# A change to a kernel

A Trainium2 kernel in raw Bass. Each change is traced through the code before it is run; then its result is given, and at the end why.

## The inputs

From the reference program:

~~~python
kernel_name = 'mk_macaron_d1_jaxref_r8_d97eaf'
_drawn_inputs = setup_inputs
def setup_inputs(seed: int=0):
    np.random.seed(seed)
    _w = jnp.asarray
    def _L0_attn_setup():
        import jax, jax.numpy as jnp
        import numpy as np
        HIDDEN = 128
        TILE = 128
        key = jax.random.key(seed)
        ks = jax.random.split(key, 9)
        B, S, D = (2, 512, HIDDEN)
        s = 1.0 / np.sqrt(D)
        return {'batch': jax.random.normal(ks[0], (B, S, D), jnp.float32), 'Wq': jax.random.normal(ks[1], (D, D), jnp.float32) * s, 'bq': jax.random.normal(ks[2], (D,), jnp.float32) * 0.01, 'Wk': jax.random.normal(ks[3], (D, D), jnp.float32) * s, 'bk': jax.random.normal(ks[4], (D,), jnp.float32) * 0.01, 'Wv': jax.random.normal(ks[5], (D, D), jnp.float32) * s, 'bv': jax.random.normal(ks[6], (D,), jnp.float32) * 0.01, 'Wo': jax.random.normal(ks[7], (D, D), jnp.float32) * s, 'bo': jax.random.normal(ks[8], (D,), jnp.float32) * 0.01}
    _L0_attn_in = _L0_attn_setup()
    def _L0_ffn_setup():
        import jax, jax.numpy as jnp
        import numpy as np
        TOP_K = 2
        E = 8
        D = 128
        F = 256
        B, S = (2, 128)
        key = jax.random.key(seed)
        ks = jax.random.split(key, 8)
        sc = 0.02
        return {'x_bsD': jax.random.normal(ks[0], (B, S, D), dtype=jnp.float32), 'router_DE': jax.random.normal(ks[1], (D, E), dtype=jnp.float32) * sc, 'w_in_shared_FD': jax.random.normal(ks[2], (F, D), dtype=jnp.float32) * sc, 'w_out_shared_DF': jax.random.normal(ks[3], (D, F), dtype=jnp.float32) * sc, 'w_swiglu_FD': jax.random.normal(ks[4], (F, D), dtype=jnp.float32) * sc, 'w_in_eDF': jax.random.normal(ks[5], (E, D, F), dtype=jnp.float32) * sc, 'w_swiglu_eDF': jax.random.normal(ks[6], (E, D, F), dtype=jnp.float32) * sc, 'w_out_eFD': jax.random.normal(ks[7], (E, F, D), dtype=jnp.float32) * sc}
    _L0_ffn_in = _L0_ffn_setup()
    _d = {'L0_attn_batch': _L0_attn_in['batch'], 'L0_attn_Wq': _L0_attn_in['Wq'], 'L0_attn_bq': _L0_attn_in['bq'], 'L0_attn_Wk': _L0_attn_in['Wk'], 'L0_attn_bk': _L0_attn_in['bk'], 'L0_attn_Wv': _L0_attn_in['Wv'], 'L0_attn_bv': _L0_attn_in['bv'], 'L0_attn_Wo': _L0_attn_in['Wo'], 'L0_attn_bo': _L0_attn_in['bo'], 'L0_ffn_router_DE': _L0_ffn_in['router_DE'], 'L0_ffn_w_in_shared_FD': _L0_ffn_in['w_in_shared_FD'], 'L0_ffn_w_out_shared_DF': _L0_ffn_in['w_out_shared_DF'], 'L0_ffn_w_swiglu_FD': _L0_ffn_in['w_swiglu_FD'], 'L0_ffn_w_in_eDF': _L0_ffn_in['w_in_eDF'], 'L0_ffn_w_swiglu_eDF': _L0_ffn_in['w_swiglu_eDF'], 'L0_ffn_w_out_eFD': _L0_ffn_in['w_out_eFD']}
    _x0 = _d['L0_attn_batch']
    _d['L0_attn_batch'] = jax.random.normal(jax.random.fold_in(jax.random.key(seed), 1), (16, 512, 128), dtype=_x0.dtype)
    del _x0
    return _d
def setup_inputs(seed=0):
    import zlib
    import numpy as np
    out = dict(_drawn_inputs(seed))
    spreads = {}
    factors = {'L0_attn_bq': 8.0,
     'L0_attn_bk': 8.0,
     'L0_attn_bv': 5.242,
     'L0_attn_bo': 5.433,
     'L0_ffn_router_DE': 8.0,
     'L0_ffn_w_in_shared_FD': 6.836,
     'L0_ffn_w_out_shared_DF': 6.76,
     'L0_ffn_w_swiglu_FD': 6.826,
     'L0_ffn_w_in_eDF': 8.0,
     'L0_ffn_w_swiglu_eDF': 8.0,
     'L0_ffn_w_out_eFD': 8.0}
    for name, (base, spread) in spreads.items():
        noise = np.random.default_rng([zlib.crc32(name.encode()), seed]).standard_normal(out[name].shape)
        drawn = base * np.exp(spread * noise) if base else spread * noise
        out[name] = jnp.asarray(drawn.astype(out[name].dtype))
    for name, factor in factors.items():
        out[name] = (out[name] * factor).astype(out[name].dtype)
    return out
~~~

## The kernel

This version passes the check below. Parts that the changes do not touch are left out, as marked.

~~~python
from contextlib import ExitStack
import concourse.bass as bass
from concourse import mybir
F32 = mybir.dt.float32
F32R = mybir.dt.float32r
BF16 = mybir.dt.bfloat16
I32 = mybir.dt.int32
U32 = mybir.dt.uint32
ACT = mybir.ActivationFunctionType
ALU = mybir.AluOpType
AXX = mybir.AxisListType.X
P = 128
BT = 4
TOPK = 2
EPS = 1e-5
ds = bass.ds
class Steps:
    def __init__(self, eng, sem, n=0):
        self.eng, self.sem, self.base, self.n, self.last = eng, sem, 0, n, None
    def did(self, ins):
        ins.then_inc(self.sem, 1)
        self.n += 1
        self.last = None
        return ins
    def signals(self, ins, sem, count):
        ins.then_inc(sem, 1)
        self.last = sem, count
    def mark(self):
        return self.last or (self.sem, self.base + self.n)
    def settle(self):
        self.eng.wait_ge(*self.mark())
    def enter(self, turn, per_turn):
        self.before = self.base + self.n
        self.base, self.n = self.before + turn * per_turn, 0
    def leave(self, turns, per_turn):
        assert self.n == per_turn, f"steps in a turn of the loop: {self.n}, not {per_turn}"
        self.base, self.n = self.before + turns * per_turn, 0
# ... lines 38 to 40 left out
        self.live = not isinstance(i, int) or 0 <= i < total
def rolled(eng, total, ahead, behind, body, steps=None, per_turn=0, n=2, peel=2):
    first = -(-(behind + peel) // n) * n
    turns = (total - ahead - first) // n
    def peeled(i):
        body(lambda k: At(i + k, (i + k) % n, (i + k) // n, total))
    for i in range(-ahead, first):
        peeled(i)
    with eng.Fori(0, turns) as r:
        if steps:
            steps.enter(r, per_turn)
        for u in range(n):
            body(lambda k: At(first + r * n + (u + k), (first + u + k) % n, r + (first + u + k) // n, total))
        if steps:
            steps.leave(turns, per_turn)
    for i in range(first + turns * n, total + behind):
        peeled(i)
def due(count):
    return not isinstance(count, int) or count > 0
def macaron(nc, batch, wq, bq, wk, bk, wv, bv, wo, bo, router, w_in_sh, w_out_sh, w_sw_sh,
            w_in_e, w_sw_e, w_out_e, out):
    B, S, D = batch.shape
# ... lines 63 to 65 left out
    NB = T // BT
    W = BT * P
    G = S // P
# ... lines 69 to 85 left out
    with ExitStack() as ctx:
        def sb(name, shape, dt=F32):
            return ctx.enter_context(nc.sbuf_tensor(name, shape, dt))
# ... lines 89 to 92 left out
        bank = [ctx.enter_context(nc.psum_tensor(f"bank{i}", [P, 512], F32)) for i in range(8)]
        X = sb("X", [P, T, D])
# ... lines 95 to 109 left out
        one_row = sb("one_row", [1, P], F32R)
        ident = sb("ident", [P, P])
        before = sb("before", [P, P], BF16)
        ones = sb("ones", [P, P], BF16)
        expert_no = sb("expert_no", [P, E])
        region = sb("region", [P, E])
        dest = sb("dest", [P, TOPK, T], I32)
# ... lines 117 to 123 stand in the diff
        tile_i = sb("tile_i", [1, NT], I32)
        expert_of = sb("expert_of", [1, NT], I32)
        row_of = sb("row_of", [1, NT], I32)
        tcnt = sb("tcnt", [1, 4, E])
        tcnt_i = sb("tcnt_i", [1, 2, E], I32)
        tee = sb("tee", [1, E, E])
        tot_t = sb("tot_t", [1, 3, NT])
        XN = sb("XN", [P, 2, BT, D])
# ... lines 132 to 138 stand in the diff
        TOPI = sb("TOPI", [P, BT, 8], U32)
        TNH = sb("TNH", [P, 2, BT, TOPK])
        GATE = sb("GATE", [P, 2, BT, TOPK])
        HOT = sb("HOT", [P, BT, TOPK, E])
        HOTB = sb("HOTB", [P, BT, E], BF16)
        RANK = sb("RANK", [P, BT, E])
        PICK = sb("PICK", [P, BT, TOPK, E])
        POS = sb("POS", [P, 2, BT, TOPK], U32)
        PAY = sb("PAY", [P, 2, TOPK, BT, ROW])
        arena = sb("arena", [P, 3584])
        def view(at, *shape):
# ... lines 150 to 152 left out
            v = arena[:, at:at + size]
# ... lines 154 to 161 left out
        AN = view(0, BT, D)
# ... lines 163 to 185 left out
        k = dict((n, sem(n)) for n in (
# ... lines 187 to 190 left out
            "a_stats a_std a_normed a_turned a_copied q_made k_made v_made q_ready k_ready v_ready "
            "s_made m_ready probs_ready scaled t_even t_odd c_even c_odd av_made ot_ready proj_made updated "
            "carried_s carried_y kept_split r_stats r_std combined padded summed weights_high xt_high").split())
# ... lines 194 to 201 left out
        def pool_carry(pool, which, n):
            if due(n):
                pool.wait_ge(k[which], n)
            word = spare_p[:, 0:1] if which == "carried_s" else spare_p[:, 1:2]
            pool.tensor_tensor(word, spare_p[:, 2:3], spare_p[:, 2:3], ALU.add).then_inc(k[which], 1)
        def x_block(b):
            return X[:, ds(BT * b.i, BT), :] if not isinstance(b.i, int) else X[:, BT * b.i:BT * b.i + BT, :]
        def cut(buf, at, size):
            return buf[:, at:at + size] if isinstance(at, int) else buf[:, ds(at, size)]
        def tile_of(buf, t):
            return buf[:, t:t + 1, :] if isinstance(t, int) else buf[:, ds(t, 1), :]
        def chunk(ap, j):
            return ap[:, j * P:(j + 1) * P]
# ... lines 215 to 221 stand in the diff
            @block.sync
            def _(sp):
                for b in range(2):
                    sp.dma_start(X[:, BT * b:BT * b + BT, :], x_t[:, BT * b:BT * b + BT, :]).then_inc(x_loaded[b], 16)
                sp.wait_ge(k["consts"], 1)
                sp.dma_start(pairs[E * CAP:E * CAP + DUMMY * P, :].rearrange("(e p) r -> p e r", p=P),
                             pad_rows[:, :, :]).then_inc(k["pads_written"], 16)
# ... lines 229 to 245 left out
                act.dma_start(bq_s[:, :], bq.rearrange("(d a) -> d a", a=1)).then_inc(small, 16)
                act.dma_start(bk_s[:, :], bk.rearrange("(d a) -> d a", a=1)).then_inc(small, 16)
                act.dma_start(bias_row[:, 0, :], bv.rearrange("(a d) -> a d", a=1)).then_inc(small, 16)
                act.dma_start(bias_row[:, 1, :], bo.rearrange("(a d) -> a d", a=1)).then_inc(small, 16)
                act.wait_ge(small, 12 * 16)
                act.activation(bq_s[:, :], bq_s[:, :], ACT.Copy, scale=SCALE).then_inc(act_s, 1)
# ... lines 252 to 258 stand in the diff
                st.settle()
                st.did(pool.affine_select(out=ident[:, :], in_=ident[:, :], compare_op=ALU.not_equal, fill=1.0,
                                          base=0, pattern=[[-1, P]], channel_multiplier=1))
                st.did(pool.affine_select(out=before[:, :], in_=before[:, :], compare_op=ALU.is_gt, fill=0.0,
                                          base=0, pattern=[[1, P]], channel_multiplier=-1))
                st.did(pool.affine_select(out=upto[:, :, :], in_=upto[:, :, :], compare_op=ALU.is_ge, fill=0.0,
                                          base=0, pattern=[[1, E], [-1, E]], channel_multiplier=0))
                pool.tensor_copy(pad_rows[:, :, D:D + 1].bitcast(I32), ints[:, 0:E].unsqueeze(2)).then_inc(k["consts"], 1)
# ... lines 267 to 269 left out
                st.settle()
# ... lines 271 to 273 left out
                st.settle()
                st.did(pool.iota(ints[:, 0:E], pattern=[[CAP, E]], base=0, channel_multiplier=0))
                st.settle()
                st.did(pool.tensor_copy(region[:, :], ints[:, 0:E]))
                st.did(pool.tensor_copy(next_row[:, :], ints[:, 0:E]))
                st.settle()
                pool.wait_ge(k["pads_written"], 16)
                st.did(pool.iota(ints[:, 0:E], pattern=[[P, E]], base=PADS, channel_multiplier=1))
                st.settle()
                st.did(pool.tensor_copy(pad_rows[:, :, D:D + 1].bitcast(I32), ints[:, 0:E].unsqueeze(2)))
                st.settle()
            @block.tensor
            def _(pe):
                pe.wait_ge(k["small_loaded"], 12 * 16)
                pe.wait_ge(pool_s, 12)
                for c in range(4):
                    pe.transpose(chunk(bank[0], c), wst[:, c, :], ident[:, :])
                for n in range(4):
                    pe.transpose(chunk(bank[1], n), XN[:, 0, n, :], ident[:, :])
                for c in range(FC):
                    mm = pe.transpose(chunk(bank[2], c), wst[:, 4 + c, :], ident[:, :])
                mm.then_inc(k["prep_transposed"], 1)
            @block.vector
            def _(dve):
# ... lines 298 to 302 left out
                st.settle()
                st.did(dve.tensor_copy(SHH[:, :], SHT))
                dve.wait_ge(pool_s, 12)
                st.did(dve.tensor_copy(one_row[:, :], ones[0:1, :]))
                st.did(dve.tensor_copy(bias_parts[:, 0, :, :], bias_row[:, :, :]))
                st.settle()
# ... lines 309 to 311 left out
                st.settle()
                vec_at.append(st.n)
        def dve_table(dve, st, ffn):
            st.settle()
# ... lines 316 to 318 left out
            st.settle()
            st.did(dve.tensor_scalar(tcnt_i[:, 0, :], cnt, float(P - 1), None, ALU.add))
            st.settle()
            st.did(dve.tensor_scalar(tcnt_i[:, 1, :], tcnt_i[:, 0, :], 7, None, ALU.arith_shift_right))
            st.settle()
            st.did(dve.tensor_copy(tiles, tcnt_i[:, 1, :]))
            st.settle()
            st.did(dve.tensor_tensor(tee[:, :, :], upto[:, :, :], tiles.unsqueeze(1).to_broadcast([1, E, E]), ALU.mult))
            st.settle()
            st.did(dve.tensor_reduce(ends, tee[:, :, :], AXX, ALU.add))
            st.settle()
# ... lines 330 to 332 left out
            st.settle()
            ex, gone, row = tot_t[:, 0, :], tot_t[:, 1, :], tot_t[:, 2, :]
            st.did(dve.tensor_reduce(ex, tbl, AXX, ALU.add))
            st.settle()
            st.did(dve.tensor_tensor(tbl, tbl, tiles.unsqueeze(1).to_broadcast([1, NT, E]), ALU.mult))
            st.settle()
            st.did(dve.tensor_reduce(gone, tbl, AXX, ALU.add))
            st.did(dve.tensor_scalar(expert_of[:, :], ex, float(E - 1), None, ALU.min))
            st.settle()
            st.did(dve.tensor_tensor(row, tile_no[:, :], gone, ALU.subtract))
            st.did(dve.tensor_scalar(ex, ex, float(CAP), None, ALU.mult))
            st.settle()
            st.did(dve.scalar_tensor_tensor(out=row_of[:, :], in0=row, scalar=float(P), in1=ex,
                                            op0=ALU.mult, op1=ALU.add))
            st.signals(dve.tensor_copy(next_row[:, :], region[:, :]), k["table_done"], ffn + 1)
            st.settle()
        def sp_pad(sp, ffn):
# ... lines 350 to 352 left out
            for e in range(E):
                row = sp.snap(pads[e], min_val=e * CAP, max_val=e * CAP + N)
                sp.dma_start(pairs[ds(row, P), :], pad_rows[:, e, :]).then_inc(k["padded"], 16)
# ... lines 356 to 360 left out
        def pe_route(pe, b, done):
            n = done + b.i
            pe.wait_ge(k["normed"], n + 1)
            for j in range(BT):
                mm = pe.transpose(chunk(xt_bank(done), j), XN[:, b.buf, j, :], ident[:, :])
            mm.then_inc(k["xt_turned"], 1)
        def pe_score(pe, b, done):
            n = done + b.i
            pe.wait_ge(k["xt_copied"], n + 1)
            if done and due(n):
# ... lines 371 to 375 left out
        def pe_rank(pe, b, done):
# ... lines 377 to 379 left out
            pe.matmul(rk, before[:, :], hot, start=True, stop=False)
            for s in range(1, BT):
                pe.matmul(rk[:, s * E:], ones[:, :], hot[:, 0:(BT - s) * E], start=False, stop=(s == BT - 1))
            tot = bank[1][:, BT * E:(BT + 1) * E]
            for j in range(BT):
                mm = pe.matmul(tot, ones[:, :], hot[:, j * E:(j + 1) * E], start=(j == 0), stop=(j == BT - 1))
# ... lines 386 to 397 left out
        def act_payload(act, b, done):
            n = done + b.i
            act.wait_ge(k["gate_done"], n + 1)
            if due(BT * TOPK * 16 * (done // 2 + b.uses)):
                act.wait_ge(scattered[b.buf], BT * TOPK * 16 * (done // 2 + b.uses))
            for j in range(BT):
                ins = act.activation(PAY[:, b.buf, 1, j, 0:D], XN[:, b.buf, j, :], ACT.Copy,
                                     scale=GATE[:, b.buf, j, 1:2])
            ins.then_inc(k["pay1"], 1)
        def dve_moments(dve, st, b, which, sem_, count):
            dve.wait_ge(sem_, count)
            carry(dve, 1 + which)
            for j in range(BT):
                st.did(dve.bn_stats(ST[:, which, j, :], tile_of(X, BT * b.i + j).rearrange("p a d -> p (a d)")))
            return st.mark()
        def dve_mean_var(dve, st, b, which, after, name, done):
            dve.wait_ge(*after)
# ... lines 415 to 428 stand in the diff
                dve.wait_ge(k["pay1"], n - 1)
            for j in range(BT):
                t = BT * b.i + j
                ins = dve.tensor_scalar(XN[:, b.buf, j:j + 1, :], tile_of(X, t), MV[:, 1, j, 0:1],
                                        RST[:, 1, j:j + 1], ALU.subtract, ALU.mult)
            st.signals(ins, k["normed"], n + 1)
        def act_high(act, b):
            act.activation(XTH[:, b.buf, :], xt_bank(0)[:, :], ACT.Copy).then_inc(k["xt_high"], 1)
        def dve_low(dve, st, b):
            dve.wait_ge(k["xt_high"], b.i + 1)
            st.signals(dve.tensor_tensor(XTL[:, b.buf, :], XT32[:, b.buf, :], XTH[:, b.buf, :].bitcast(F32),
# ... lines 440 to 442 left out
        def dve_low_kept(dve, st, b):
            dve.wait_ge(k["xt_high"], NB + b.i + 1)
            st.signals(dve.tensor_tensor(XTL[:, b.buf, :], cut(XTR, W * b.i, W), XTH[:, b.buf, :].bitcast(F32),
                                         ALU.subtract), k["kept_split"], b.i + 1)
        def dve_top(dve, st, b, done):
# ... lines 448 to 450 left out
            st.settle()
            carry(dve)
            for j in range(BT):
                ins = dve.max(TOP[:, b.buf, j, :], SC[:, j, :])
            st.signals(ins, k["topped"], n + 1)
            st.settle()
# ... lines 457 to 459 left out
            st.settle()
# ... lines 461 to 464 left out
            st.settle()
            st.signals(dve.tensor_tensor(HOTB[:, :, :], HOT[:, :, 0, :], HOT[:, :, 1, :], ALU.add), k["picked"], n + 1)
        def dve_payload(dve, st, b, done):
            n = done + b.i
            dve.wait_ge(k["tanh_done"], n + 1)
            if due(BT * TOPK * 16 * (done // 2 + b.uses)):
                dve.wait_ge(scattered[b.buf], BT * TOPK * 16 * (done // 2 + b.uses))
            st.signals(dve.tensor_scalar(GATE[:, b.buf, :, :], TNH[:, b.buf, :, :], 0.5, 0.5, ALU.mult, ALU.add), k["gate_done"], n + 1)
            where = dest[:, :, BT * b.i:BT * b.i + BT] if isinstance(b.i, int) else dest[:, :, ds(BT * b.i, BT)]
            st.did(dve.tensor_copy(PAY[:, b.buf, :, :, D:D + 1].bitcast(I32), where.unsqueeze(3)))
            st.settle()
            for j in range(BT):
                ins = dve.tensor_scalar(PAY[:, b.buf, 0, j, 0:D], XN[:, b.buf, j, :],
                                               GATE[:, b.buf, j, 0:1], None, ALU.mult)
            st.signals(ins, k["pay0"], n + 1)
        def dve_place(dve, st, b, done):
            dve.wait_ge(k["ranked"], done + b.i + 1)
            st.did(dve.tensor_tensor(RANK[:, :, :], bank[1][:, 0:BT * E].rearrange("p (j e) -> p j e", e=E),
                                     next_row[:, :].unsqueeze(1).to_broadcast([P, BT, E]), ALU.add))
            st.settle()
            st.signals(dve.tensor_tensor(next_row[:, :], bank[1][:, BT * E:(BT + 1) * E], next_row[:, :], ALU.add), k["rank_read"], done + b.i + 1)
            st.did(dve.tensor_tensor(PICK[:, :, :, :], HOT[:, :, :, :],
                                     RANK[:, :, :].unsqueeze(2).to_broadcast([P, BT, TOPK, E]), ALU.mult))
            st.settle()
            with nc.allow_low_precision(reason="row numbers: whole, below 2^24"):
                st.signals(dve.tensor_reduce(POS[:, b.buf, :, :], PICK[:, :, :, :], AXX, ALU.add), k["placed"], done + b.i + 1)
        def pool_scatter(pool, b, done):
            n = done + b.i
            pool.wait_ge(k["pay0"], n + 1)
            pool.wait_ge(k["pay1"], n + 1)
            pool.wait_ge(k["placed"], n + 1)
            pool_carry(pool, "carried_s", n)
            for j in range(BT):
                for c in range(TOPK):
                    pool.indirect_dma_start(pairs, bass.IndirectOffsetOnAxis(ap=POS[:, b.buf, j, c:c + 1], axis=0),
                                            PAY[:, b.buf, c, j, :], None).then_inc(scattered[b.buf], 16)
        def pe_shared_up(pe, b, done):
# ... lines 502 to 504 left out
            for c in range(FC):
                if due(n):
# ... lines 507 to 514 left out
        def act_shared(act, b, done):
            n = done + b.i
            for c in range(FC):
                act.wait_ge(k[f"up{c}"], n + 1)
                act.activation(SSG[:, c, :], bank[2 + 2 * c][:, :], ACT.Silu).then_inc(k[f"silu{c}"], 1)
        def dve_shared_mul(dve, st, b, done):
            n = done + b.i
            for c in range(FC):
                dve.wait_ge(k[f"silu{c}"], n + 1)
                st.signals(dve.tensor_tensor(SHH_T[:, b.buf, c * W:(c + 1) * W], bank[3 + 2 * c][:, :], SSG[:, c, :], ALU.mult), k[f"hid{c}"], n + 1)
        def pe_shared_down(pe, b, done):
            n = done + b.i
            pe.wait_ge(k["hid1"], n + 1)
            if (done or isinstance(n, int)) and due(n):
# ... lines 529 to 534 left out
        def dve_shared_add(dve, st, b, done):
            dve.wait_ge(k["down"], done + b.i + 1)
            st.signals(dve.scalar_tensor_tensor(out=x_block(b), in0=bank[6][:, :].rearrange("p (j d) -> p j d", d=D),
                                            scalar=0.5, in1=x_block(b), op0=ALU.mult, op1=ALU.add), k["shared_added"], done + b.i + 1)
        with nc.Block() as block:
# ... lines 540 to 548 left out
            def _(dve):
                st = Steps(dve, vec, vec_at[0])
                def body(at):
                    ahead, new, b, c = at(2), at(1), at(0), at(-1)
                    if new.live:
                        rst = dve_rstd(dve, st, new, 1, "r_std", 0)
                    if new.live:
                        dve.wait_ge(*rst)
                        dve_norm(dve, st, new, 0)
                    if b.live:
                        dve_top(dve, st, b, 0)
                        dve_shared_mul(dve, st, b, 0)
                    if new.live:
                        dve_low(dve, st, new)
                    if ahead.live:
                        seen = dve_moments(dve, st, ahead, 1, x_loaded[ahead.buf], 16 * (ahead.uses + 1))
                    if b.live:
                        dve_payload(dve, st, b, 0)
                    if ahead.live:
                        dve_mean_var(dve, st, ahead, 1, seen, "r_stats", 0)
                    if b.live:
                        dve_place(dve, st, b, 0)
                    if c.live:
                        dve_shared_add(dve, st, c, 0)
                    if isinstance(b.i, int) and 0 <= b.i < PARTS:
                        dve.wait_ge(k["weights_high"], 1)
                        part = slice(b.i * E * 2 * F // PARTS, (b.i + 1) * E * 2 * F // PARTS)
                        st.did(dve.tensor_tensor(WEL[:, part], stage[:, part], WEH[:, part].bitcast(F32),
                                                 ALU.subtract))
                rolled(dve, NB, 2, 1, body, st, 2 * 14)
# ... lines 579 to 581 left out
            def _(act):
                def body(at):
                    ahead, new, b = at(2), at(1), at(0)
                    if b.live:
                        act_shared(act, b, 0)
                        act_gates(act, b, 0)
                    if new.live:
                        act_copy_xt(act, new, 0)
# ... lines 590 to 598 stand in the diff
                rolled(act, NB, 2, 0, body)
            @block.tensor
            def _(pe):
                def body(at):
                    new, b, c = at(1), at(0), at(-1)
                    if b.live:
                        pe_shared_up(pe, b, 0)
                    if new.live:
                        pe_route(pe, new, 0)
                    if c.live:
                        pe_shared_down(pe, c, 0)
                    if b.live:
                        pe_rank(pe, b, 0)
                    if new.live:
                        pe_score(pe, new, 0)
# ... lines 614 to 620 stand in the diff
            first = done == 0
            ffn = 0 if first else 1
            with nc.Block() as block:
                @block.vector
                def _(dve):
                    st = Steps(dve, vec, vec_at[0])
                    def body(at):
                        nx, t, od = at(2), at(0), at(-2)
                        if t.live:
                            dve.wait_ge(k["e_silu"], done + t.i + 1)
                            st.signals(dve.tensor_tensor(H[:, t.buf % 2, :], bank[2 + t.buf % 2][:, F:2 * F],
                                                     SG[:, t.buf % 2, :], ALU.mult), k["e_hid"], done + t.i + 1)
                        if od.live:
                            dve.wait_ge(k["e_down"], done + od.i + 1)
                            if due(16 * (done // SLOTS + od.uses)):
                                dve.wait_ge(y_sent[od.buf], 16 * (done // SLOTS + od.uses))
                            st.signals(dve.tensor_scalar(YO[:, od.buf, :], bank[6 + od.buf % 2][:, 0:D], 0.5, None,
                                                     ALU.mult), k["e_out"], done + od.i + 1)
                        if nx.live:
                            dve.wait_ge(k["xs_high"], done + nx.i + 1)
                            st.signals(dve.tensor_tensor(XSL[:, nx.buf % 2, :], bank[nx.buf % 2][:, 0:P],
                                                     XSH[:, nx.buf % 2, :].bitcast(F32), ALU.subtract), k["xs_low"], done + nx.i + 1)
                    rolled(dve, NT, 2, 2, body, st, 0, n=SLOTS, peel=SLOTS)
                    vec_at[0] = st.base + st.n
                @block.gpsimd
                def _(pool):
                    def send(at):
                        t = at(0)
# ... lines 649 to 653 left out
                    rolled(pool, NT, 0, 0, send, n=SLOTS)
# ... lines 655 to 657 left out
                def _(sp):
                    rows = [sp.alloc_register(f"row{ffn}_{i}") for i in range(SLOTS)]
                    def load(r):
                        sp.reg_load(rows, row_of[0:1, ds(r * SLOTS, SLOTS)])
                        for u in range(SLOTS):
                            row = sp.snap(rows[u], min_val=0, max_val=E * CAP + (DUMMY - 1) * P)
                            if due((r + done // SLOTS) * 16):
# ... lines 665 to 670 left out
                def _(act):
                    def body(at):
                        nx, t, ld = at(2), at(0), at(-1)
                        if t.live:
                            act.wait_ge(k["e_up"], done + t.i + 1)
                            act.activation(SG[:, t.buf % 2, :], bank[2 + t.buf % 2][:, 0:F], ACT.Silu)\
                               .then_inc(k["e_silu"], 1)
                        if ld.live:
                            act.wait_ge(k["e_turned"], done + ld.i + 1)
                            act.activation(HT[:, ld.buf % 2, :], bank[4 + ld.buf % 2][:, 0:F], ACT.Copy)\
                               .then_inc(k["e_copied"], 1)
                        if nx.live:
                            act.wait_ge(k["xs_turned"], done + nx.i + 1)
                            act.activation(XSH[:, nx.buf % 2, :], bank[nx.buf % 2][:, 0:P], ACT.Copy)\
                               .then_inc(k["xs_high"], 1)
                    rolled(act, NT, 2, 1, body, n=SLOTS)
                @block.tensor
                def _(pe):
# ... lines 689 to 692 left out
                    def body(nx, t, ld, od, up_reg, down_reg, wanted=None):
                        if t.live:
                            e = expert(up_reg)
                            ps = bank[2 + t.buf % 2][:, :]
                            hi, lo = XSH[:, t.buf % 2, :], XSL[:, t.buf % 2, :]
                            pe.wait_ge(k["xs_low"], done + t.i + 1)
                            pe.matmul(ps, lo, WEH[:, ds(e * 2 * F, 2 * F)], start=True, stop=False)
                            pe.matmul(ps, hi, WEL[:, ds(e * 2 * F, 2 * F)], start=False, stop=False)
                            pe.matmul(ps, hi, WEH[:, ds(e * 2 * F, 2 * F)], start=False, stop=True)\
                              .then_inc(k["e_up"], 1)
                        if od.live:
                            e = expert(down_reg)
                        if wanted:
                            pe.reg_load(*wanted)
                        if od.live:
                            pe.wait_ge(k["e_copied"], done + od.i + 1)
                            if not t.live:
                                pe.wait_ge(k["e_out"], done + od.i - 1)
                            for c in range(FC):
                                mm = pe.matmul(bank[6 + od.buf % 2][:, 0:D], HT[:, od.buf % 2, c * P:(c + 1) * P],
                                               WOE[:, ds(e * FC * D + c * D, D)], start=(c == 0), stop=(c == FC - 1))
                            mm.then_inc(k["e_down"], 1)
                        if ld.live:
                            pe.wait_ge(k["e_hid"], done + ld.i + 1)
                            for c in range(FC):
                                mm = pe.transpose(chunk(bank[4 + ld.buf % 2], c), H[:, ld.buf % 2, c * P:(c + 1) * P],
                                                  ident[:, :])
                            mm.then_inc(k["e_turned"], 1)
                        if nx.live:
                            pe.wait_ge(xs_loaded[nx.buf], 16 * (done // SLOTS + nx.uses + 1))
                            pe.transpose(bank[nx.buf % 2][:, 0:P], XS[:, nx.buf, 0:D], ident[:, :])\
                              .then_inc(k["xs_turned"], 1)
                    def some(lo, hi):
                        of = range(max(lo - 2, 0), min(hi, NT))
                        pe.reg_load(regs[:len(of)], expert_of[0:1, of[0]:of[-1] + 1])
                        for i in range(lo, hi):
                            def at(d):
                                return At(i + d, (i + d) % SLOTS, (i + d) // SLOTS, NT)
                            body(at(2), at(0), at(-1), at(-2), regs[of.index(i)] if i in of else None,
# ... lines 732 to 735 left out
                    with pe.Fori(0, turns) as r:
                        for u in range(SPAN):
# ... lines 738 to 743 left out
                            def at(d):
                                return At(r * SPAN + (4 + u + d), (4 + u + d) % SLOTS,
                                          r * (SPAN // SLOTS) + (4 + u + d) // SLOTS, NT)
                            body(at(2), at(0), at(-1), at(-2), regs[v + 2], regs[v], wanted)
                    some(4 + turns * SPAN, NT + 2)
        experts(0)
        def load_y(sp, b, done):
            if due(done + b.i - 1):
# ... lines 752 to 755 left out
        def pool_sum(pool, b, done):
            pool.wait_ge(y_loaded[b.buf], 32 * (done // 2 + b.uses + 1))
            pool.tensor_tensor(Y2[:, b.buf, 0, :, :], Y2[:, b.buf, 0, :, :], Y2[:, b.buf, 1, :, :], ALU.add)\
                .then_inc(k["summed"], 1)
        def dve_add_results(dve, st, b, done):
            dve.wait_ge(k["summed"], done + b.i + 1)
            st.signals(dve.tensor_tensor(x_block(b), x_block(b), Y2[:, b.buf, 0, :, :], ALU.add),
                       k["combined"], done + b.i + 1)
            return st.mark()
        with nc.Block() as block:
            @block.sync
            def _(sp):
                rolled(sp, NB, 0, 0, lambda at: load_y(sp, at(0), 0))
                sp_pad(sp, 1)
            @block.vector
            def _(dve):
                st = Steps(dve, vec, vec_at[0])
                def maximum(b, a):
                    dve.wait_ge(k["s_made"], BT * b.i + (a + 1))
                    st.signals(dve.tensor_reduce(NM[:, b.buf, a, :],
                                                 bank[4 + a % 2][:, :].rearrange("p (g c) -> p g c", c=P),
                                                 AXX, ALU.max, negate=True), k["m_ready"], BT * b.i + (a + 1))
                def normalise(new):
                    for j in range(BT):
                        ins = dve.tensor_scalar(AN[:, j:j + 1, :], tile_of(X, BT * new.i + j),
                                                MV[:, 0, j, 0:1], RST[:, 0, j:j + 1],
                                                ALU.subtract, ALU.mult)
                    st.signals(ins, k["a_normed"], new.i + 1)
                def update(c):
                    dve.wait_ge(k["proj_made"], c.i + 1)
                    st.signals(dve.tensor_tensor(x_block(c), bank[3][:, :].rearrange("p (j d) -> p j d", d=D),
                                                 x_block(c), ALU.add), k["updated"], c.i + 1)
                    return st.mark()
                def weight(b, n, after):
                    dve.wait_ge(*after)
                    sm = SUM[:, b.buf, :, :]
                    if n == 0:
                        ins = dve.reciprocal(R1[:, :, :], sm)
                    elif n == 1:
                        ins = dve.tensor_tensor(R2[:, :, :], R1[:, :, :], sm, ALU.mult)
                    elif n == 2:
                        ins = dve.tensor_reduce(R3[:, :, :], R2[:, :, :].unsqueeze(2), AXX, ALU.add)
                    elif n == 3:
                        ins = dve.tensor_scalar(R3[:, :, :], R3[:, :, :], 1e-6, None, ALU.add)
                    elif n == 4:
                        ins = dve.reciprocal(R4[:, :, :], R3[:, :, :])
                    else:
                        ins = dve.tensor_tensor(R2[:, :, :], R1[:, :, :], R4[:, :, :].to_broadcast([P, BT, G]),
                                                ALU.mult)
                    st.did(ins)
                    return st.mark()
                def scale(b, a):
                    e3 = big[:, b.buf, a, :].rearrange("p (g c) -> p g c", c=P)
                    st.signals(dve.tensor_tensor(e3, e3, R2[:, a, :].unsqueeze(2).to_broadcast([P, G, P]),
                                                 ALU.mult), k["scaled"], BT * b.i + (a + 1))
                def body(at):
                    ahead, new, b, c, upd, old, out = (at(d) for d in range(2, -5, -1))
# ... lines 813 to 815 left out
                    if c.live:
                        st.settle()
                        for a in range(BT):
                            scale(c, a)
                    if new.live:
                        rst_new = dve_rstd(dve, st, new, 0, "a_std", 0)
                    if old.live:
                        rst_old = dve_rstd(dve, st, old, 1, "r_std", NB)
# ... lines 824 to 828 left out
                    if upd.live:
                        updated = update(upd)
                    if old.live:
                        dve.wait_ge(*rst_old)
                        dve_norm(dve, st, old, NB)
# ... lines 834 to 838 left out
                    if ahead.live:
                        added = dve_add_results(dve, st, ahead, 0)
                    if b.live:
                        r1 = weight(b, 0, (k["probs_ready"], BT * (b.i + 1)))
                    if upd.live:
                        seen_u = dve_moments(dve, st, upd, 1, *updated)
                    if b.live:
                        r2 = weight(b, 1, r1)
                    if ahead.live:
                        seen = dve_moments(dve, st, ahead, 0, *added)
                    if b.live:
                        r3 = weight(b, 2, r2)
                    if upd.live:
                        dve_mean_var(dve, st, upd, 1, seen_u, "r_stats", NB)
                    if b.live:
                        r3 = weight(b, 3, r3)
                    if ahead.live:
                        dve_mean_var(dve, st, ahead, 0, seen, "a_stats", 0)
# ... lines 857 to 859 left out
                    if old.live:
                        dve_top(dve, st, old, NB)
                rolled(dve, NB, 2, 4, body, st, 2 * 25)
# ... lines 863 to 865 left out
            def _(act):
                def exps(b, a):
                    act.wait_ge(k["m_ready"], BT * b.i + (a + 1))
                    for g in range(G):
                        ins = act.activation(big[:, b.buf, a, g * P:(g + 1) * P], chunk(bank[4 + a % 2], g),
                                             ACT.Exp, bias=NM[:, b.buf, a, g:g + 1],
                                             accum_out=SUM[:, b.buf, a, g:g + 1])
                    ins.then_inc(k["probs_ready"], 1)
# ... lines 874 to 881 left out
                def body(at):
                    ahead, new, b, c, upd, old, out = (at(d) for d in range(2, -5, -1))
                    if b.live:
                        exps(b, 0)
                        exps(b, 1)
                        act.wait_ge(k["v_made"], b.i + 1)
                        act.activation(V[:, b.buf, :, :].rearrange("p g d -> p (g d)"), bank[0][:, :], ACT.Copy)\
                           .then_inc(k["v_ready"], 1)
                        exps(b, 2)
                    if c.live:
                        copy_turned(c, 0)
                        copy_turned(c, 1)
                    if b.live:
                        exps(b, 3)
                    if c.live:
                        copy_turned(c, 2)
                    if new.live:
                        act.wait_ge(k["a_turned"], new.i + 1)
                        act.activation(AXT, bank[0][:, :], ACT.Copy).then_inc(k["a_copied"], 1)
                    if c.live:
                        copy_turned(c, 3)
                    if old.live:
                        act_copy_xt(act, old, NB)
                    if new.live:
                        act.wait_ge(k["q_made"], new.i + 1)
                        act.activation(QT, bank[4][:, :], ACT.Identity, bias=bq_s[:, :], scale=SCALE)\
# ... lines 908 to 917 stand in the diff
                        act.wait_ge(k["av_made"], 4 * (c.i + 1))
                        act.activation(OT, bank[2][:, :], ACT.Copy).then_inc(k["ot_ready"], 1)
                rolled(act, NB, 2, 4, body)
            @block.tensor
            def _(pe):
                def pe_bias(ps, n):
                    for part in range(2):
# ... lines 925 to 934 left out
                def turn(c, g):
# ... lines 936 to 938 left out
                    for a in range(BT):
                        mm = pe.transpose(chunk(bank[6 + g % 2], a), big[:, c.buf, a, g * P:(g + 1) * P],
                                          ident[:, :])
# ... lines 942 to 947 left out
                def body(at):
                    new, b, c, old, out = at(1), at(0), at(-1), at(-3), at(-4)
# ... lines 950 to 956 left out
                    if new.live:
                        pe.wait_ge(k["a_normed"], new.i + 1)
                        if due(new.i):
                            pe.wait_ge(k["v_ready"], new.i)
                        for j in range(BT):
                            mm = pe.transpose(chunk(bank[0], j), AN[:, j, :], ident[:, :])
# ... lines 963 to 970 left out
                    if old.live:
                        pe_route(pe, old, NB)
                    if new.live:
                        pe.wait_ge(k["a_copied"], new.i + 1)
                        if due(BT * new.i - 1):
# ... lines 976 to 978 left out
                        if due(BT * new.i):
# ... lines 980 to 982 left out
                    if old.live:
                        pe_score(pe, old, NB)
# ... lines 985 to 999 left out
                        pe_bias(bank[3], 1)
                        for j in range(BT):
                            mm = pe.matmul(chunk(bank[3], j), OT[:, j * P:(j + 1) * P], WT4[:, 3, :],
                                           start=False, stop=(j == BT - 1))
                        mm.then_inc(k["proj_made"], 1)
                rolled(pe, NB, 1, 4, body)
# ... lines 1006 to 1012 stand in the diff
                        pool.wait_ge(k["gate_done"], NB + out.i + 1)
                        if due(BT * TOPK * 16 * (NB // 2 + out.uses)):
                            pool.wait_ge(scattered[out.buf], BT * TOPK * 16 * (NB // 2 + out.uses))
                        pool.tensor_tensor(PAY[:, out.buf, 1, :, 0:D], XN[:, out.buf, :, :],
                                           GATE[:, out.buf, :, 1:2].to_broadcast([P, BT, D]), ALU.mult)\
                            .then_inc(k["pay1"], 1)
                        pool_scatter(pool, out, NB)
# ... lines 1020 to 1025 stand in the diff
        experts(NT)
        with nc.Block() as block:
            @block.sync
            def _(sp):
                def body(at):
                    b, old = at(0), at(-2)
                    if b.live:
                        load_y(sp, b, NB)
                    if old.live:
                        sp.wait_ge(k["combined"], NB + old.i + 1)
                        if due(16 * old.uses):
                            sp.wait_ge(stored[old.buf], 16 * old.uses)
                        sp.dma_start(out_t[:, BT * old.i:BT * old.i + BT, :] if isinstance(old.i, int)
                                     else out_t[:, ds(BT * old.i, BT), :], x_block(old)).then_inc(stored[old.buf], 16)
                rolled(sp, NB, 0, 2, body)
# ... lines 1041 to 1043 left out
            def _(pool):
                rolled(pool, NB, 0, 0, lambda at: pool_sum(pool, at(0), NB))
            @block.tensor
            def _(pe):
                def body(at):
                    new, b = at(1), at(0)
                    if new.live:
                        pe_shared_up(pe, new, NB)
                    if b.live:
                        pe_shared_down(pe, b, NB)
                rolled(pe, NB, 1, 0, body)
            @block.scalar
            def _(act):
                def body(at):
                    nxt, new = at(2), at(1)
                    if nxt.live:
                        act_high_kept(act, nxt)
                    if new.live:
                        act_shared(act, new, NB)
                rolled(act, NB, 2, 0, body)
            @block.vector
            def _(dve):
                st = Steps(dve, vec, vec_at[0])
                def body(at):
                    nxt, new, b = at(2), at(1), at(0)
                    if new.live:
                        dve_shared_mul(dve, st, new, NB)
                    if nxt.live:
                        dve_low_kept(dve, st, nxt)
                    if b.live:
                        dve_shared_add(dve, st, b, NB)
                        dve.wait_ge(k["shared_added"], NB + b.i + 1)
                        dve_add_results(dve, st, b, NB)
                rolled(dve, NB, 2, 0, body, st, 0)
# ... lines 1078 to 1095 left out
~~~

## The check

Each version is built for the chip and then run in the instruction-level simulator with its race detector on. The run must end, and the outputs must be finite and agree with the reference within bounds. A version can fail by a data race, a semaphore race, a deadlock, NaN or inf, wrong values, a read of memory that it has not written, or a refusal by the build. The simulator fills memory that was never written with NaN and refuses most reads of bytes that still belong to an earlier tile. The race detector takes semaphore waits and drains, with what follows from them, as order. Queue order serves between TensorE's matmuls and transposes, except in the row-tile case below; on another engine it does not order a compute instruction's write after an earlier compute instruction's read, whatever the distance. It also counts as data races, when nothing orders them, two engines on one PSUM bank and 32-partition quadrant, reads included; two matmuls from different row tiles of one tiling mode into one bank and quadrant; and two Pool instructions in which different Q7 cores both read or both write the same 16 partitions, the cores being counted from each operand's start partition. A wait on an engine's compute instruction covers its earlier compute instructions. Most reads of SBUF or PSUM bytes last written under another tensor's name are refused, padding included.

## Change 1, to the kernel above

~~~diff
--- before.py
+++ after.py
@@ -117,7 +117,7 @@
         pad_rows = sb("pad_rows", [P, E, ROW])
         pad_at = sb("pad_at", [1, E], I32)
         next_row = sb("next_row", [P, E])
-        eps_c = sb("eps_c", [P, 1])
+        minus_half = sb("minus_half", [P, BT])
         ints = sb("ints", [P, E * 2], I32)
         tile_no = sb("tile_no", [1, NT])
         upto = sb("upto", [1, E, E])
@@ -132,7 +132,7 @@
         XT32 = sb("XT32", [P, 2, W])
         ST = sb("ST", [P, 2, BT, 6])
         MV = sb("MV", [P, 2, BT, 2])
-        SD = sb("SD", [P, 2, BT])
+        VE = sb("VE", [P, 2, BT])
         RST = sb("RST", [P, 2, BT])
         SC = sb("SC", [P, BT, E])
         TOP = sb("TOP", [P, 2, BT, 8])
@@ -215,7 +215,6 @@
         wst = view(0, 6, D)
         spare_v = sb("spare_v", [1, 5])
         spare_p = sb("spare_p", [1, 3])
-        spare_a = sb("spare_a", [P, 1])
         vec_at = []
         stage = big[:, :, :, :].rearrange("p a b w -> p (a b w)")
         with nc.Block() as block:
@@ -252,7 +251,7 @@
             @block.gpsimd
             def _(pool):
                 st = Steps(pool, pool_s)
-                for m, v in ((ident, 0.0), (before, 1.0), (ones, 1.0), (eps_c, EPS), (spare_p, 0.0), (pad_rows, 0.0),
+                for m, v in ((ident, 0.0), (before, 1.0), (ones, 1.0), (minus_half, -0.5), (spare_p, 0.0), (pad_rows, 0.0),
                              (upto, 1.0)):
                     st.did(pool.memset(m[tuple(slice(None) for _ in m.shape)], v))
                 st.did(pool.iota(ints[:, 0:E], pattern=[[P, E]], base=PADS + E * P, channel_multiplier=1))
@@ -415,14 +414,15 @@
             carry(dve, 3 + which)
             for j in range(BT):
                 ins = dve.bn_aggr(MV[:, which, j, :], ST[:, which, j, :])
-            st.signals(ins, k[name], done + b.i + 1)
-        def act_std(act, b, which, stats, name, done):
-            act.wait_ge(k[stats], done + b.i + 1)
-            act.activation(SD[:, which, :], MV[:, which, :, 1], ACT.Sqrt, bias=eps_c[:, :]).then_inc(k[name], 1)
+            st.did(ins)
+            st.settle()
+            st.signals(dve.tensor_scalar(VE[:, which, :], MV[:, which, :, 1], EPS, None, ALU.add), k[name],
+                       done + b.i + 1)
+        def pool_rstd(pool, b, which, stats, name, done):
+            pool.wait_ge(k[stats], done + b.i + 1)
+            pool.tensor_tensor(RST[:, which, :], VE[:, which, :], minus_half[:, :], ALU.pow).then_inc(k[name], 1)
         def dve_rstd(dve, st, b, which, name, done):
-            dve.wait_ge(k[name], done + b.i + 1)
-            st.did(dve.reciprocal(RST[:, which, :], SD[:, which, :]))
-            return st.mark()
+            return k[name], done + b.i + 1
         def dve_norm(dve, st, b, done):
             n = done + b.i
             if done:
@@ -590,9 +590,6 @@
                         act_high(act, new)
                     if b.live:
                         act_payload(act, b, 0)
-                    if ahead.live:
-                        act_std(act, ahead, 1, "r_stats", "r_std", 0)
-                    act.activation(spare_a[:, :], eps_c[:, :], ACT.Silu)
                     if isinstance(b.i, int) and b.i == -1:
                         act.wait_ge(k["weights_loaded"], 48)
                         act.activation(WEH[:, :], stage, ACT.Copy).then_inc(k["weights_high"], 1)
@@ -614,7 +611,13 @@
                 rolled(pe, NB, 1, 1, body)
             @block.gpsimd
             def _(pool):
-                rolled(pool, NB, 0, 0, lambda at: pool_scatter(pool, at(0), 0))
+                def body(at):
+                    ahead, b = at(2), at(0)
+                    if ahead.live:
+                        pool_rstd(pool, ahead, 1, "r_stats", "r_std", 0)
+                    if b.live:
+                        pool_scatter(pool, b, 0)
+                rolled(pool, NB, 2, 0, body)
                 for s in scattered:
                     pool.wait_ge(s, BT * TOPK * 16 * NB // 2)
         def experts(done):
@@ -908,10 +911,6 @@
                            .then_inc(k["q_ready"], 1)
                         act.wait_ge(k["k_made"], new.i + 1)
                         act.activation(KT, bank[5][:, :], ACT.Identity, bias=bk_s[:, :]).then_inc(k["k_ready"], 1)
-                    if ahead.live:
-                        act_std(act, ahead, 0, "a_stats", "a_std", 0)
-                    if upd.live:
-                        act_std(act, upd, 1, "r_stats", "r_std", NB)
                     if old.live:
                         act_gates(act, old, NB)
                     if c.live:
@@ -1006,7 +1005,7 @@
             @block.gpsimd
             def _(pool):
                 def body(at):
-                    ahead, old, out = at(2), at(-3), at(-4)
+                    ahead, upd, old, out = at(2), at(-2), at(-3), at(-4)
                     if ahead.live:
                         pool_sum(pool, ahead, 0)
                     if out.live:
@@ -1020,6 +1019,10 @@
                     if old.live:
                         pool.wait_ge(k["xt_copied"], NB + old.i + 1)
                         pool.tensor_copy(cut(XTR, W * old.i, W), XT32[:, old.buf, :]).then_inc(k["xt_split"], 1)
+                    if upd.live:
+                        pool_rstd(pool, upd, 1, "r_stats", "r_std", NB)
+                    if ahead.live:
+                        pool_rstd(pool, ahead, 0, "a_stats", "a_std", 0)
                 rolled(pool, NB, 2, 4, body)
                 for s in scattered:
                     pool.wait_ge(s, BT * TOPK * 16 * NB)
~~~

### Trace

1. The hunks, in order.
   - `eps_c` [P,1] becomes `minus_half` [P,BT], fp32.
   - `SD` becomes `VE` [P,2,BT], the same size.
   - `spare_a` [P,1] goes.
   - The Pool memset list has `(minus_half, -0.5)` in the place of `(eps_c, EPS)`.
   - `dve_mean_var` counts `bn_aggr` with `st.did`, settles, then writes `VE` and signals `k[name]`. `act_std` goes, `pool_rstd` writes `RST` and signals `r_std`/`a_std`, and `dve_rstd` only returns a pair.
   - First routing block: ScalarE loses `act_std` and the Silu on `spare_a`. Pool gets a body with `pool_rstd(ahead)` before `pool_scatter(b)`, rolled with `ahead` 2.
   - Attention block: ScalarE loses two `act_std` calls. Pool gains `upd = at(-2)` and two `pool_rstd` calls at the end of its body.

2. Setup counts. Does the wait `pool_s, 12` still hold? The memset loop still has seven entries, each one `did`, so later counts are the same. `minus_half` has two dims and the slice tuple is built from its shape. It is written before the end of the setup block, and the first `pool_rstd` is in a later block. Growth is 12 bytes per partition less 4 for `spare_a`; a full total cannot be formed from the printed lines.

3. Steps per turn. `leave` asserts 28 steps in the first loop and 50 in the second. Before, `dve_rstd` did one step and `dve_mean_var` none; now it is none and one. The first body calls each once (`new`; `ahead`). The second calls each twice (`new`, `old`; `upd`, `ahead`). Two bodies make a turn, so 28 and 50 stand.

4. Operands. `VE[:, which, :]` is [P,4] and `MV[:, which, :, 1]` is [P,4] with step 2, all fp32 in SBUF. `pool_rstd` takes `VE` and `minus_half`, both [P,4] from partition 0, so core k works on its own 16 partitions and PSUM is not touched. Is `ALU.pow` allowed on Pool in `tensor_tensor`? The Trainium skill does not say; it remains the one open point on the build. The value is (var + 1e-5)^-0.5, which is the reciprocal of the old square root. Variance is non-negative, so the base is positive and no NaN arises.

5. RAW in `dve_mean_var`. `bn_aggr` writes `MV`, `st.settle()` waits on its `vec` count, then `tensor_scalar` reads `MV`. The Trainium skill's VectorE page says DRAIN does not make a same-engine read-after-write safe; the settle closes this. Its signal on `r_stats` lets Pool read `VE`, and Pool's signal on `r_std` lets VectorE read `RST`. `dve.wait_ge(*rst)` stands before `dve_norm(dve, st, new, 0)` and `dve.wait_ge(*rst_old)` before the norm of `old`. The wait for `rst_new` before `normalise` is in lines left out.

6. First block, trip by trip. NB = 64/4 = 16. For Pool, first = 2 and turns = (16-2-2)/2 = 6: peeled i = -2..1, rolled 2..13, peeled 14, 15. `ahead` reaches 15 at i = 13, and at 14 it is not live.
   - i = -2: VectorE does block 0 statistics, `r_stats` = 1; Pool waits for 1 and makes `r_std` = 1.
   - i = -1: VectorE waits `r_std` ≥ 1, norms block 0, `r_stats` = 2; Pool gives `r_std` = 2.
   - i = 5: Pool waits `r_stats` ≥ 8, which VectorE signals in body 5 after `dve_payload` and before `dve_place`. Then it scatters block 5 with `placed` ≥ 6.
   - i = 13: `r_stats` ≥ 16, the last.

7. Can Pool and VectorE lock? VectorE body i+1 waits `r_std` ≥ i+3, the first action of Pool body i. Pool reaches it after scatter i-1, which needs `pay0`, `pay1` and `placed` at i, all from bodies i-1. `pay1` on ScalarE needs `gate_done` of body i-1 and scatters of block i-3. Every edge points back, so there is no cycle.

8. Overwrites of the small buffers. The next `VE` write is in a body where VectorE has already waited for the `r_std` that Pool signalled after reading `VE`. `RST` is read by norm(i+1) in body i, and Pool rewrites it after `r_stats` i+3 from a later VectorE instruction, which covers the norm. `MV` is read by that norm too; `bn_aggr` comes after `dve.wait_ge(*after)` on the moments' mark, later than the norm. The previous `tensor_scalar` read of `MV` is covered by the `r_std` wait.

9. What did the old wait on the reciprocal also cover? It covered every earlier VectorE instruction; the new wait covers only those up to the last `dve_mean_var`. The norm of i+1 writes `XN[buf]`, read by `dve_payload(i-1)` in body i-1. That payload stands before `dve_mean_var(ahead)` there, so `r_stats` i+2, then `r_std` i+2, covers it. `dve_place(i-1)` and `dve_shared_add(i-2)` fall outside. The first leaves reads of `HOT`, but `HOT` is rewritten after settles inside `dve_top`; the second writes X block i-2, while the norm reads block i+1. `ST` at body -1, where no `dve_top` runs, was read by `bn_aggr(0)`, settled before `r_stats` 1.

10. Same question in the attention block. `scale(c)` reads `R2` just before the old reciprocal. Does `weight(b, 1)` overwrite `R2` unordered? It waits on `r1`, the `vec` mark of `weight(b, 0)`, issued after the scales, so they are covered. `weight(b, 0)` rewrites `R1` after the `st.settle()` at the head of `c.live`, past the last body's readers. `ST[:, 0]` and `ST[:, 1]` were read before signals whose Pool answers `a_std` and `r_std` carry back.

11. ScalarE lost waits on `r_stats`/`a_stats`. `act_copy_xt` in the first block writes the `XT32` slot read by `dve_low` two blocks earlier. The chain `normed`, then `xt_turned`, which lets bank data exist, comes after that VectorE read; the wait line inside `act_copy_xt` is left out. `TNH` in the first block is covered by `gate_done` in `act_payload` of the previous body. In attention, `exps` waits `m_ready` of the current block, later than the `SUM` reads two bodies back. `SSG` depends on the hidden waits of `pe_shared_up`; of the banks it refills, `bank[3 + 2 * c]` is read by the same VectorE multiply that reads `SSG`.

12. Attention block on Pool. Body i: sum of i+2, payload and scatter of i-4, copy of `XTR` for i-3, then `r_stats` ≥ 16+i-1 for `upd` and `a_stats` ≥ i+3 for `ahead`. VectorE signals these in that order in body i. At i = -2 only `ahead` = 0 is live, `a_std` becomes 1, and VectorE needs it at i = -1. At i = 2, `upd` = 0 needs `r_stats` ≥ 17, after 16 from the first block; VectorE wants `r_std` 17 at i = 3. At i = 17, `upd` = 15 needs 32. Pool's `xt_copied` wait before the new work needs ScalarE body i, whose exps, turned copies and `xt_turned` come from bodies i or earlier. VectorE body i itself waits only for Pool's sum in body i and root results of body i-1, so no ring closes.

13. Semaphore ownership. `r_std` and `a_std` are now raised by Pool alone and in order, with block ends between uses; each wait matches one increment. Sequence `carried_s` is as before.

14. Weighing. No data race, lock or count error was found. The riskiest new access is Pool's write to `RST`, closed by `pool.wait_ge(k[stats], done + b.i + 1)` behind the norm that read it. What is left is whether `ALU.pow` is taken on Pool and the covering waits in omitted lines. The forecast is that the version passes.

Verdict before the run: it passes the check (chance of passing: 83 in 100).

### Result

The version failed with a data race.

~~~text
RaceCondition: Single-core race (core 0)
WRITE(XN) without proper synchronization with prior op READ(XN) which is Activation instruction #22, but this WRITE is only synchronized with Activation instructions through #21.
Prior Instruction I-979 : ACT Activation wait:S[gate_done]>=1 out=[dt.float32@PAY_set+516:[[2064, 128], [1, 128]]] in=[dt.float32@XN_set:[[1024, 128], [1, 128]], 0, dt.float32@GATE_set+1:[[16, 128], [1, 1]], 0] func=ActivationFunctionType.Copy 
Current Instruction I-354 : DVE TensorScalarPtr wait:S[r_std]>=3 out=[dt.float32@XN_set:[[1024, 128], [1, 128]]] in=[dt.float32@X_set+1024:[[8192, 128], [1, 128]], dt.float32@MV_set+8:[[16, 128], [1, 1]], dt.float32@RST_set+4:[[8, 128], [1, 1]]] op0=AluOpType.subtract reverse0=False op1=AluOpType.mult reverse1=False apply_transpose=False is_tensor_scalar_addr=False is_scalar_tensor_tensor=False is_tensor_tensor_scan=False negate_second_output=False 
~~~

## Trying a fix

The message pairs VectorE's norm of block 2, in `r_std` >= 3, writing row 0 of `XN` slot 0, with ScalarE's `act_payload` of block 0, in `gate_done` >= 1, Activation #22, still reading that row; VectorE is ordered only through #21. `act_std` used to follow `act_payload` in ScalarE's body, so `r_std` covered that read. Change 1's Pool `pool_rstd` precedes its scatter and brings no such order. Step 9 counted only VectorE's `dve_payload` as a reader of `XN`. The guard `if done:` skips the `pay1` wait in the first block. A repair must put the payload of block n-2, `pay1` >= n-1, before the norm. Widening that guard does this for every block; the attention norm already waits, so no other printed place needs it.

~~~diff
--- before.py
+++ after.py
@@ -426,5 +426,5 @@
         def dve_norm(dve, st, b, done):
             n = done + b.i
-            if done:
+            if due(n - 1):
                 dve.wait_ge(k["pay1"], n - 1)
             for j in range(BT):
~~~

Block 2 now waits for `pay1` >= 1, and block i+1 for the payload of i-1. Blocks 0 and 1 skip the wait; in the attention block the condition always holds. The old root came after the same ScalarE payload, so the wait adds no cycle. It also restores the order over ScalarE's other work of that body. No step count or space changes. The remaining risk is a second lost order in the attention block, resting on omitted waits. Chance of passing: 86 in 100.

The patched version passed the check.

The run confirms that ordering the norm behind `pay1` removes the race, and the check found no second fault behind it; the patched version was not run on a chip. The patch cures the fault and keeps the whole change. What it gives up is the overlap of block n's norm with block n-2's payload, which the kernel before the change did not have either. No other printed place needs mending.

## Why change 1 failed

A wait on an engine's compute instruction covers that engine's earlier compute instructions and what that engine had itself waited for; it covers the work of an engine that used to raise the semaphore only where one of those waits reaches that work. The rule comes from the check's text and the code's waits; the Trainium skill's architecture page says that engines run in parallel and synchronize only through semaphores. Before the change, program order on ScalarE protected the slot. On a chip the norm could overwrite block 0 before ScalarE has scaled it; not run.

The trace in hindsight. Step 9 went wrong. It asked what the old wait covered and answered "It covered every earlier VectorE instruction". That is true of the wait on the reciprocal's count, but the wait on `r_std` before it was met by ScalarE and covered ScalarE's readers too.

Step 11 looked at the waits ScalarE lost, but not at the order that its removed increments had carried to VectorE. Step 14 repeated the gap with "No data race, lock or count error was found".

Step 12 is also wrong in its word "only": the attention norm waits for `pay1` too, which Pool raises there in body i-1. That edge points back, so the step's conclusion that no ring closes stands.

Step 4's open point on `ALU.pow` is closed: both versions were built with it, and the patched version passed.

To carry over. When a semaphore's increment moves to another engine, list what the old engine did before that increment, and find for each buffer it read or wrote a remaining order that puts the next conflicting access after it. A direct wait skipped in one phase, as by `if done:`, may have been relying on it.
